# A change to a kernel

A Trainium2 kernel in raw Bass. Each change is traced through the code before it is run; then its result is given, and at the end why.

## The inputs

From the reference program:

~~~python
kernel_name = 'mk_flamingo_gated_d1_seqx_r4_070a16'
~~~

The reference program's inputs, by name, type and shape:

~~~text
x: float32 [16, 112, 256]
ctx_1024: float32 [16, 375, 256]
mask_BxS2_if0: int32 [16, 375]
g_xattn: float32 [1]
g_ffn: float32 [1]
L0_xattn_Wq: float32 [256, 256]
L0_xattn_Wk: float32 [256, 256]
L0_xattn_Wv: float32 [256, 256]
L0_xattn_Wo: float32 [256, 256]
L0_xattn_bo: float32 [256]
L0_ffn_ln_w: float32 [256]
L0_ffn_ln_b: float32 [256]
L0_ffn_router_w: float32 [256, 8]
L0_ffn_gate_w: float32 [8, 256, 512]
L0_ffn_up_w: float32 [8, 256, 512]
L0_ffn_down_w: float32 [8, 512, 256]
L0_ffn_sh_gate: float32 [256, 512]
L0_ffn_sh_up: float32 [256, 512]
L0_ffn_sh_down: float32 [512, 256]
~~~

## The kernel

This version passes the check below. Parts that the changes do not touch are left out, as marked.

~~~python
from contextlib import ExitStack
import concourse.bass as bass
from concourse import mybir
F32 = mybir.dt.float32
BF16 = mybir.dt.bfloat16
I32 = mybir.dt.int32
U32 = mybir.dt.uint32
ALU = mybir.AluOpType
ACT = mybir.ActivationFunctionType
AX = mybir.AxisListType
B, S, D = 16, 112, 256
NK = 375
H, HD = 16, 16
E, FF = 8, 512
EPS = 1e-5
P = 128
T = B * S
KC = D // P
FC = FF // P
KEY_CHUNKS = [(0, 128), (128, 128), (256, NK - 256)]
HH = H // 2
PARTS = 3
K_PARTS = [0, 1, 2, 0, 1, 0]
Q_PARTS = [0, 0, 0, 1, 1, 2]
NPAIR = len(K_PARTS)
ROWS = NPAIR * HD
SHIFT_ROWS = 2
STACK = ROWS + SHIFT_ROWS
VW = HD + 1
HQ = HH * S
NB = 4 * S // 32
G, GB = 4, 4
GT = GB * S
TILES = (T + E * (P - 1)) // P
XROW = D + 1
NOBODY = 1 << 20
def build(nc, x, ctx, g_xattn, g_ffn, Wq, Wk, Wv, Wo, bo, ln_w, ln_b, router_w, gate_w, up_w, down_w,
          sh_gate, sh_up, sh_down, out):
    stack = ExitStack()
    with stack:
        def sem(name):
            return stack.enter_context(nc.semaphore(name))
        def sb(name, shape, dt=F32, scope=stack):
            return scope.enter_context(nc.sbuf_tensor(name, shape, dt))
        def bank(name, n=1):
            return stack.enter_context(nc.psum_tensor(name, [P, n * 512], F32))
        def need(eng, s, count):
            if not (isinstance(count, int) and count <= 0):
# ... lines 49 to 62 stand in the diff
        su = sb("su", [P, KC, FF])
        sd = sb("sd", [P, FC, D])
        rw = sb("rw", [P, KC, E])
# ... lines 66 to 68 left out
        gates = sb("gates", [P, 2])
# ... lines 70 to 77 left out
        negmax = sb("negmax", [S, H])
        mparts = sb("mparts", [S, H, SHIFT_ROWS], BF16)
        lower = sb("lower", [S, S])
        ones = sb("ones", [S, P])
# ... lines 82 to 110 stand in the diff
        scaled = sb("scaled", [P, NB, 32], scope=s1)
# ... lines 112 to 117 stand in the diff
        xe = sb("xe", [S, B, XROW], scope=s2)
        silu = [sb(f"silu{p}", [P, GT], scope=s2) for p in range(2)]
        hT = sb("hT", [P, FC, GT], scope=s2)
# ... lines 121 to 127 left out
        before = sb("before", [S, B + 1, E], scope=s2)
# ... lines 129 to 142 left out
        gact = sb("gact", [P, FF], scope=s2)
        hrow = sb("hrow", [P, FF], scope=s2)
        hrT = sb("hrT", [P, FC, P], scope=s2)
# ... lines 146 to 156 stand in the diff
        w2_in = sem("w2_in")
# ... lines 158 to 175 stand in the diff
        xn_ok, xt_done, xt_ok = sem("xn_ok"), sem("xt_done"), sem("xt_ok")
# ... lines 177 to 184 stand in the diff
        mt_done, mt_ok = sem("mt_done"), sem("mt_ok")
        sc_done, exp_ok, pv_done = sem("sc_done"), sem("exp_ok"), sem("pv_done")
        turned_ok, rec_ok, scaled_ok, att_ok = sem("turned_ok"), sem("rec_ok"), sem("scaled_ok"), sem("att_ok")
        wo_done, x2_ok = sem("wo_done"), sem("x2_ok")
        const_ok, s2_init, s2_fill = sem("const_ok"), sem("s2_init"), sem("s2_fill")
# ... lines 190 to 208 left out
        def stats(ve, first):
# ... lines 210 to 213 left out
            nc.vector.tensor_tensor(tmp[:, cols], me, mo, ALU.subtract).then_inc(lnv, 1)
            nc.vector.tensor_tensor(var[:, cols], ve_, vo, ALU.add).then_inc(lnv, 1)
            ve.wait_ge(lnv, first + 3)
# ... lines 217 to 219 left out
            ve.wait_ge(lnv, first + 6)
            nc.vector.scalar_tensor_tensor(out=var[:, cols], in0=tmp[:, cols], scalar=0.25, in1=var[:, cols],
# ... lines 222 to 227 stand in the diff
                src = ctx[bass.ds(b, 1)]
                sp.dma_start(cin[p][:, 0:2, :], src[:, 0:256, :].rearrange("a (c p) d -> p (a c) d", p=P))\
# ... lines 230 to 290 stand in the diff
                    sp.dma_start(kst[p][row:row + n * HD, hh * HH * NK:(hh + 1) * HH * NK],
                                 src[:, 0:n].rearrange("a t d e k -> (a t d) (e k)")).then_inc(k_in[p][hh], 16)
                    row += n * HD
# ... lines 294 to 312 stand in the diff
                sp.dma_start(out_rows[:, bass.ds(GB * g, GB), :], xall[:, bass.ds(GB * g, GB), :]).then_inc(resid_out, 16)
            def load_rows(t, p):
                need(sp, xst_done, t - 1)
                need(sp, who_ok, t - 1)
                sp.dma_start(xs[p][:, :], xs_dram[bass.ds(t * P, P), :]).then_inc(xs_in[p], 16)
            sp.wait_ge(scat, 16 * B)
# ... lines 319 to 325 left out
        def _(pe):
            def tr(out_, in_, n):
                return nc.tensor.transpose(out_, in_, ident[0:n, 0:n])
# ... lines 329 to 338 left out
            for g in range(4):
                for o in range(KC):
                    mm = tr((b3, b4)[g // 2][:, (g % 2) * D + o * P:(g % 2) * D + (o + 1) * P],
                            woX[:, o, g].rearrange("p j two d -> p (j two d)"), P)
# ... lines 343 to 382 stand in the diff
                    if bb == 0:
                        need(pe, xt_ok, i)
                    for k in range(KC):
# ... lines 386 to 398 left out
                project_q(0, o)
# ... lines 400 to 412 stand in the diff
                need(pe, x2_ok, b - 2 + hh)
                for h in range(HH):
                    hd = hh * HH + h
                    mm = nc.tensor.transpose(b7.bitcast(BF16)[ROWS:STACK, h * S:(h + 1) * S], mparts[:, hd, :],
                                             identb[0:S, 0:S])
                mm.then_inc(mt_done, 1)
            def scores(b, p, hh, c):
                n = 6 * b + 3 * hh + c
# ... lines 421 to 437 stand in the diff
                        for j in range(4):
                            h = 4 * g + j
                            col = (2 * hh + g) * S
                            mm = nc.tensor.matmul(b6[32 * j:32 * j + VW, col:col + S], vst[p][0:n, c, hh * HH + h, :],
                                                  pT[hh][0:n, c, h * S:(h + 1) * S], start=(c == 0), stop=(c == 2))
                mm.then_inc(pv_done, 1)
            def output(b, turns):
                pe.wait_ge(att_ok, b + 1)
                pe.wait_ge(mt_ok, turns)
                for g in range(4):
# ... lines 448 to 487 stand in the diff
                pe.wait_ge(xfb_ok, g + 1)
                need(pe, y_ok, 2 * g - 2)
                for k in range(KC):
# ... lines 491 to 516 left out
            def down(g, last=False):
                pe.wait_ge(h_ok, FC * g + FC)
                for j in range(2):
# ... lines 520 to 524 left out
                    for i in range(2):
                        for f in range(FC):
                            at = (2 * j + i) * S
# ... lines 528 to 616 left out
        def _(act):
            def copy(o, i_, scale=1.0):
                return nc.scalar.activation(o, i_, ACT.Copy, scale=scale)
# ... lines 620 to 628 left out
            copy(wvT[:, :, :].rearrange("p k d -> p (k d)"), b1).then_inc(wT_ok, 1)
            act.wait_ge(wT_done, 3)
            for ko in range(4):
# ... lines 632 to 666 stand in the diff
                act.wait_ge(xt_done, 2 * i + 2)
                copy(xnT[:, :, bass.ds(2 * S * i, 2 * S)], b6[:, 0:4 * S].rearrange("p (k n) -> p k n", k=KC))\
                    .then_inc(xt_ok, 1)
            def q_part(g, o):
                act.wait_ge(qmm, 2 * g + o + 1)
                need(act, q_out[o], 16 * NPAIR * g)
                copy(qp[o][:, 0, :], (b0, b1)[o][:, 0:GT]).then_inc(q1_ok, 1)
# ... lines 674 to 683 left out
            def exps(b, hh, c):
                n = KEY_CHUNKS[c][1]
                act.wait_ge(sc_done, 6 * b + 3 * hh + c + 1)
# ... lines 687 to 708 stand in the diff
                act.wait_ge(q_out[p], 16 * NPAIR * G)
# ... lines 710 to 720 stand in the diff
            def silu_chunk(g, f):
# ... lines 722 to 724 left out
                nc.scalar.activation(silu[f % 2][:, :], (b3, b5)[f % 2][:, 0:GT], ACT.Silu).then_inc(silu_ok, 1)
# ... lines 726 to 751 left out
            tile(TILES - 1, last=True)
        @block.vector
        def _(ve):
# ... lines 755 to 761 stand in the diff
                last = nc.vector.tensor_copy(woX[:, o, :, :, 0, :], wraw[:, 3, o, :].rearrange("p (g j d) -> p g j d", g=4, j=4))
            last.then_inc(wox_ok, 1)
# ... lines 764 to 801 stand in the diff
                need(ve, xt_done, b - 1)
                nc.vector.tensor_scalar(xn[p][:, :], xall[:, bass.ds(b, 1), :].rearrange("p a n -> p (a n)"),
                                        mean[:, bass.ds(b, 1)], rstd[:, bass.ds(b, 1)],
                                        ALU.subtract, ALU.mult).then_inc(xn_ok, 1)
# ... lines 806 to 812 left out
            def q_rest(g, o):
                ve.wait_ge(q1_ok, 2 * g + o + 1)
                need(ve, q3_ok, 2 * g - 1 + o)
                nc.vector.tensor_tensor(qr[o][:, :], (b0, b1)[o][:, 0:GT], qp[o][:, 0, :], ALU.subtract).then_inc(qr_ok, 1)
            for o in range(2):
                q_rest(0, o)
# ... lines 819 to 831 stand in the diff
                ve.wait_ge(red, 16 * b + (hh + 1) * HH)
                need(ve, mt_done, 2 * b + hh - 1)
                nc.vector.tensor_copy(mparts[:, own, 0], negmax[:, own]).then_inc(mp1, 1)
                ve.wait_ge(mp1, 2 * b + hh + 1)
                nc.vector.tensor_tensor(mparts[:, own, 1], negmax[:, own], mparts[:, own, 0], ALU.subtract)\
                    .then_inc(mp_ok, 1)
            def turn_out(b):
                ve.wait_ge(pv_done, 2 * b + 2)
                need(ve, scaled_ok, b)
                nc.vector.transpose(turned[:, :, :].rearrange("p a n -> p (a n)"), b6[:, 0:4 * S]).then_inc(turned_ok, 1)
                ve.wait_ge(turned_ok, b + 1)
                nc.vector.reciprocal(rec[:, :], turned[:, :, HD]).then_inc(rec_ok, 1)
# ... lines 844 to 847 left out
            def add_attention(b):
                ve.wait_ge(wo_done, b + 1)
                xb = xall[:, bass.ds(b, 1), :].rearrange("p a n -> p (a n)")
                nc.vector.scalar_tensor_tensor(out=xb, in0=b7[0:S, 0:D], scalar=tanhs[0:S, 0:1], in1=xb,
# ... lines 852 to 886 stand in the diff
            def normalise(g):
                need(ve, base_ok, g)
                for i in range(GB):
                    b = bass.ds(GB * g + i, 1)
                    nc.vector.tensor_scalar(xn2[:, i, :], xall[:, b, :].rearrange("p a n -> p (a n)"), mean[:, b], rstd[:, b],
                                            ALU.subtract, ALU.mult).then_inc(xn2_ok, 1)
# ... lines 893 to 1039 left out
        def _(pool):
# ... lines 1041 to 1044 left out
            nc.gpsimd.memset(woX[:, :, :, :, :, :], 0.0).then_inc(fill_ok, 1)
            nc.gpsimd.memset(zrow[:, 0:D], 0.0).then_inc(fill_ok, 1)
            nc.gpsimd.memset(zrow[:, D:XROW].bitcast(I32), NOBODY).then_inc(fill_ok, 1)
            nc.gpsimd.memset(mhalf[:, :], -0.5).then_inc(fill_ok, 1)
            nc.gpsimd.memset(ones[:, :], 1.0).then_inc(fill_ok, 1)
            pool.wait_ge(fill_ok, 5)
            nc.gpsimd.affine_select(out=lower[:, :], in_=ones[:, 0:S], compare_op=ALU.is_gt, fill=0.0, base=0,
                                    pattern=[[1, S]], channel_multiplier=-1).then_inc(const_ok, 1)
# ... lines 1053 to 1067 stand in the diff
            pool.wait_ge(rs_ok, 1)
            nc.gpsimd.tensor_tensor(rstd[:, :], tmp[:, :], mhalf[:, :], ALU.pow).then_inc(rs_ok, 1)
            def q_parts(g, o):
                pool.wait_ge(q2_ok, 2 * g + o + 1)
                nc.gpsimd.tensor_tensor(qp[o][:, 2, :], qr[o][:, :], qp[o][:, 1, :], ALU.subtract).then_inc(q3_ok, 1)
            for o in range(2):
                q_parts(0, o)
# ... lines 1075 to 1088 stand in the diff
            pool.wait_ge(tb_ok, 1)
            pool.wait_ge(xn_ok, B)
            nc.gpsimd.tensor_tensor(xall[:, :, :], xall[:, :, :], bo_b[:, None, :].broadcast_to([S, B, D]),
                                    ALU.add).then_inc(xb_ok, 1)
            def scale_out(b):
                pool.wait_ge(rec_ok, b + 1)
# ... lines 1095 to 1103 stand in the diff
                nc.gpsimd.memset(resid[p][:, :], 0.0).then_inc(s2_fill, 1)
# ... lines 1105 to 1176 left out
~~~

## The check

Each version is built for the chip and then run in the instruction-level simulator with its race detector on. The run must end, and the outputs must be finite and agree with the reference within bounds. A version can fail by a data race, a semaphore race, a deadlock, NaN or inf, wrong values, a read of memory that it has not written, or a refusal by the build. The simulator fills memory that was never written with NaN and refuses most reads of bytes that still belong to an earlier tile. The race detector takes semaphore waits and drains, with what follows from them, as order. Queue order serves between TensorE's matmuls and transposes, except in the row-tile case below; on another engine it does not order a compute instruction's write after an earlier compute instruction's read, whatever the distance. It also counts as data races, when nothing orders them, two engines on one PSUM bank and 32-partition quadrant, reads included; two matmuls from different row tiles of one tiling mode into one bank and quadrant; and two Pool instructions in which different Q7 cores both read or both write the same 16 partitions, the cores being counted from each operand's start partition. A wait on an engine's compute instruction covers its earlier compute instructions. Most reads of SBUF or PSUM bytes last written under another tensor's name are refused, padding included.

## Change 1, to the kernel above

~~~diff
--- before.py
+++ after.py
@@ -49,14 +49,12 @@
                 eng.wait_ge(s, count)
         k_dram = nc.dram_tensor("k_parts_dram", [B, 2, PARTS, HD, HH, NK], BF16).ap()
         q_dram = nc.dram_tensor("q_parts_dram", [B, 2, NPAIR, HD, HH, S], BF16).ap()
-        v_dram = nc.dram_tensor("v_dram", [B, P, 3 * H * VW], F32).ap()
         xs_dram = nc.dram_tensor("sorted_rows_dram", [TILES * P, XROW], F32).ap()
         resid_dram = nc.dram_tensor("resid_dram", [T, D], F32).ap()
         ident = sb("ident", [P, P])
         identb = sb("identb", [P, P], BF16)
         woT = sb("woT", [P, 4, D])
         xall = sb("xall", [S, B, D])
-        eg = sb("eg", [P, E, KC, FF])
         eu = sb("eu", [P, E, KC, FF])
         ed = sb("ed", [P, E, FC, D])
         sg = sb("sg", [P, KC, FF])
@@ -82,29 +80,26 @@
         iota_e = sb("iota_e", [S, E])
         iota_t = sb("iota_t", [P, TILES])
         start_t = sb("start_t", [P, TILES])
+        s1 = ExitStack()
+        cin = [sb(f"cin{p}", [P, 3, D], scope=s1) for p in range(2)]
+        ctxT = [sb(f"ctxT{p}", [P, KC, NK + 1], scope=s1) for p in range(2)]
+        kp = sb("kp", [P, 2, PARTS, NK], BF16, scope=s1)
+        kr = sb("kr", [P, 2, NK], scope=s1)
+        vst = [sb(f"vst{p}", [P, 3, H, VW], scope=s1) for p in range(2)]
+        wkT = sb("wkT", [P, KC, D], scope=s1)
+        wvT = sb("wvT", [P, KC, D], scope=s1)
+        zrow = sb("zrow", [P, XROW], scope=s1)
+        kst = [sb(f"kst{p}", [STACK, H * NK + 16], BF16, scope=s1) for p in range(2)]
+        qst = [sb(f"qst{p}", [STACK, H * S], BF16, scope=s1) for p in range(2)]
         s0 = ExitStack()
-        cin = [sb(f"cin{p}", [P, 3, D], scope=s0) for p in range(2)]
-        ctxT = [sb(f"ctxT{p}", [P, KC, NK + 1], scope=s0) for p in range(2)]
-        kp = [sb(f"kp{p}", [P, 2, PARTS, NK], BF16, scope=s0) for p in range(2)]
-        kr = [sb(f"kr{p}", [P, 2, NK], scope=s0) for p in range(2)]
-        vg = [sb(f"vg{p}", [P, 3, H, VW], scope=s0) for p in range(2)]
         wqT = sb("wqT", [P, KC, D], scope=s0)
-        wkT = sb("wkT", [P, KC, D], scope=s0)
-        wvT = sb("wvT", [P, KC, D], scope=s0)
-        zrow = sb("zrow", [P, XROW], scope=s0)
-        s0a = ExitStack()
-        wraw = sb("wraw", [P, 4, KC, D], scope=s0a)
-        woX = sb("woX", [P, KC, 4, 4, 2, HD], scope=s0a)
-        s0a.close()
+        wraw = sb("wraw", [P, 4, KC, D], scope=s0)
+        woX = sb("woX", [P, KC, 4, 4, 2, HD], scope=s0)
         xn = [sb(f"xn{p}", [S, D], scope=s0) for p in range(2)]
         xnT = sb("xnT", [P, KC, T], scope=s0)
         qp = [sb(f"qp{p}", [P, PARTS, GT], BF16, scope=s0) for p in range(2)]
         qr = [sb(f"qr{p}", [P, GT], scope=s0) for p in range(2)]
         s0.close()
-        s1 = ExitStack()
-        kst = [sb(f"kst{p}", [STACK, H * NK + 16], BF16, scope=s1) for p in range(2)]
-        qst = [sb(f"qst{p}", [STACK, H * S], BF16, scope=s1) for p in range(2)]
-        vst = [sb(f"vst{p}", [P, 3, H, VW], scope=s1) for p in range(2)]
         pT = [sb(f"pT{hh}", [P, 3, HQ], scope=s1) for hh in range(2)]
         turned = sb("turned", [P, NB, 32], scope=s1)
         rec = sb("rec", [P, NB], scope=s1)
@@ -112,6 +107,7 @@
         att = sb("att", [P, 4 * S], scope=s1)
         s1.close()
         s2 = ExitStack()
+        eg = sb("eg", [P, E, KC, FF], scope=s2)
         xn2 = sb("xn2", [S, GB, D], scope=s2)
         xf = sb("xf", [S, GB, D], scope=s2)
         xfT = sb("xfT", [P, KC, T], scope=s2)
@@ -146,11 +142,10 @@
         resid = [sb(f"resid{p}", [P, D], scope=s2) for p in range(2)]
         orow = [sb(f"orow{p}", [P, D], scope=s2) for p in range(2)]
         s2.close()
-        pair = [bank("pairA", 2), bank("pairB", 2)]
-        single = [bank(f"single{n}") for n in range(4)]
-        b0, b1 = pair[0][:, 0:512], pair[0][:, 512:1024]
-        b2, b3 = pair[1][:, 0:512], pair[1][:, 512:1024]
-        b4, b5, b6, b7 = (s[:, :] for s in single)
+        pair = bank("pair", 2)
+        single = [bank(f"single{n}") for n in range(2, 8)]
+        b0, b1 = pair[:, 0:512], pair[:, 512:1024]
+        b2, b3, b4, b5, b6, b7 = (s[:, :] for s in single)
         ident_z, ident_ok, identb_ok = sem("ident_z"), sem("ident_ok"), sem("identb_ok")
         fill_ok = sem("fill_ok")
         w_in = sem("w_in")
@@ -158,18 +153,10 @@
         x_in, small_in, sh_in = sem("x_in"), sem("small_in"), sem("sh_in")
         exp_in = sem("exp_in")
         zero_out = sem("zero_out")
-        ones_v = sem("ones_v")
+        ones_v, turn_base = sem("ones_v"), sem("turn_base")
         wox_ok = sem("wox_ok")
         wT_done, wT_ok = sem("wT_done"), sem("wT_ok")
         woT_done, woT_ok = sem("woT_done"), sem("woT_ok")
-        cin_in = [sem(f"cin_in{p}") for p in range(2)]
-        ct_done = sem("ct_done")
-        ct_a, ct_v = sem("ct_a"), sem("ct_v")
-        kmm, vmm = sem("kmm"), sem("vmm")
-        k1_ok, kr_ok, k2_ok, k3_ok = sem("k1_ok"), sem("kr_ok"), sem("k2_ok"), sem("k3_ok")
-        v_a, v_v = sem("v_a"), sem("v_v")
-        k_out = [sem(f"k_out{p}") for p in range(2)]
-        v_out = [sem(f"v_out{p}") for p in range(2)]
         st_ok = sem("st_ok")
         lnv = sem("lnv")
         rs_ok = sem("rs_ok")
@@ -177,8 +164,14 @@
         qmm, q1_ok, qr_ok, q2_ok, q3_ok = sem("qmm"), sem("q1_ok"), sem("qr_ok"), sem("q2_ok"), sem("q3_ok")
         q_out = [sem(f"q_out{p}") for p in range(2)]
         tanh_ok, tb_ok, xb_ok = sem("tanh_ok"), sem("tb_ok"), sem("xb_ok")
+        cin_in = [sem(f"cin_in{p}") for p in range(2)]
+        ct_done = sem("ct_done")
+        ct_a, ct_v = sem("ct_a"), sem("ct_v")
+        kmm, vmm = sem("kmm"), sem("vmm")
+        k1_ok, kr_ok, k2_ok, k3_ok = sem("k1_ok"), sem("kr_ok"), sem("k2_ok"), sem("k3_ok")
+        v_a, v_v = sem("v_a"), sem("v_v")
+        k_out = [sem(f"k_out{o}") for o in range(2)]
         k_in = [[sem(f"k_in{p}{hh}") for hh in range(2)] for p in range(2)]
-        v_in = [sem(f"v_in{p}") for p in range(2)]
         ones_k = sem("ones_k")
         smax, red = sem("smax"), sem("red")
         mp1, mp_ok = sem("mp1"), sem("mp_ok")
@@ -222,6 +215,8 @@
                                            op0=ALU.mult, op1=ALU.add).then_inc(lnv, 1)
         STATS_STEPS = 7
         block = stack.enter_context(nc.Block())
+        def exists(b):
+            return not isinstance(b, int) or b < B
         @block.sync
         def _(sp):
             def load_ctx(b, p):
@@ -230,61 +225,29 @@
                     .then_inc(cin_in[p], 16)
                 sp.dma_start(cin[p][0:NK - 256, 2, :], src[:, 256:NK, :].rearrange("a p d -> (a p) d"))\
                     .then_inc(cin_in[p], 16)
+            def load_ctx_after(b, p):
+                sp.wait_ge(ct_done, 2 * b - 2)
+                load_ctx(b, p)
             def weight(dst, w):
                 return sp.dma_start(dst, w.rearrange("(k p) d -> p k d", p=P))
             weight(wraw[:, 0], Wk).then_inc(w_in, 16)
+            load_ctx(0, 0)
             weight(wraw[:, 1], Wv).then_inc(w_in, 16)
-            load_ctx(0, 0)
+            sp.dma_start(xall[:, :, :], x.rearrange("b s d -> s b d")).then_inc(x_in, 16)
             load_ctx(1, 1)
             weight(wraw[:, 2], Wq).then_inc(w2_in, 16)
             weight(wraw[:, 3], Wo).then_inc(w2_in, 16)
-            sp.dma_start(xall[:, :, :], x.rearrange("b s d -> s b d")).then_inc(x_in, 16)
             for dst, src in ((bo_b, bo), (lnw, ln_w), (lnb, ln_b)):
                 sp.dma_start(dst[:, :], src.rearrange("(a d) -> a d", a=1).broadcast_to([S, D])).then_inc(small_in, 16)
-            sp.dma_start(gates[:, 0:1], g_xattn.rearrange("(a d) -> a d", a=1).broadcast_to([P, 1]))\
-                .then_inc(small_in, 16)
-            sp.dma_start(gates[:, 1:2], g_ffn.rearrange("(a d) -> a d", a=1).broadcast_to([P, 1]))\
-                .then_inc(small_in, 16)
-            sp.wait_ge(fill_ok, 3)
-            for t in range(TILES):
-                sp.dma_start(xs_dram[t * P:(t + 1) * P, :], zrow[:, :]).then_inc(zero_out, 16)
-            def store_and_load(b, p, i, load):
-                sp.wait_ge(k3_ok, b + 1)
-                sp.dma_start(k_dram[bass.ds(b, 1)].rearrange("a h t d e k -> (d e) (a h t) k"),
-                             kp[p][:, :, :, :].rearrange("p h t k -> p (h t) k")).then_inc(k_out[p], 16)
-                sp.wait_ge(v_a, b + 1)
-                sp.wait_ge(v_v, b + 1)
-                sp.dma_start(v_dram[bass.ds(b, 1)].rearrange("a p n -> (a p) n"),
-                             vg[p][:, :, :, :].rearrange("p c h w -> p (c h w)")).then_inc(v_out[p], 16)
-                if load:
-                    sp.wait_ge(ct_done, 2 * b + 2)
-                    load_ctx(b + 2, p)
-            with sp.Fori(0, B // 2 - 1) as i:
-                for p in range(2):
-                    store_and_load(2 * i + p, p, i, True)
-                for dst, w in ((eg, gate_w), (eu, up_w), (ed, down_w)):
-                    sp.dma_start(dst[:, bass.ds(i, 1), :, :],
-                                 w[bass.ds(i, 1)].rearrange("e (k p) f -> p e k f", p=P)).then_inc(exp_in, 16)
-            for b in (B - 2, B - 1):
-                store_and_load(b, b % 2, B // 2 - 1, False)
-            for dst, w in ((eg, gate_w), (eu, up_w), (ed, down_w)):
-                sp.dma_start(dst[:, E - 1], w[E - 1].rearrange("(k p) f -> p k f", p=P)).then_inc(exp_in, 16)
-            for dst, w in ((sg, sh_gate), (su, sh_up), (sd, sh_down), (rw, router_w)):
-                weight(dst[:, :, :], w).then_inc(sh_in, 16)
-            with sp.Fori(0, G) as g:
-                for o in range(2):
-                    sp.wait_ge(q3_ok, 2 * g + o + 1)
-                    for j, part in enumerate(Q_PARTS):
-                        dst = q_dram[bass.ds(GB * g, GB), o, j].rearrange("b d e q -> (d e) b q")
-                        sp.dma_start(dst, qp[o][:, part, :].rearrange("p (b q) -> p b q", q=S))\
-                            .then_inc(q_out[o], 16)
-            for p in range(2):
-                sp.wait_ge(k_out[p], 16 * B // 2)
-                sp.wait_ge(v_out[p], 16 * B // 2)
-                sp.wait_ge(q_out[p], 16 * NPAIR * G)
-            sp.wait_ge(zero_out, 16 * TILES)
-            def load_kq(b, p, hh):
+            for n, gate in enumerate((g_xattn, g_ffn)):
+                sp.dma_start(gates[:, n:n + 1], gate.rearrange("(a d) -> a d", a=1).broadcast_to([P, 1])).then_inc(small_in, 16)
+            def store_keys(b, o):
+                sp.wait_ge(k3_ok, 2 * b + o + 1)
+                sp.dma_start(k_dram[bass.ds(b, 1), o].rearrange("a t d e k -> (d e) (a t) k"), kp[:, o, :, :])\
+                    .then_inc(k_out[o], 16)
+            def load_stack(b, p, hh):
                 need(sp, sc_done, 6 * b - 12 + 3 * hh + 3)
+                sp.wait_ge(k_out[hh], 16 * b + 16)
                 src = k_dram[bass.ds(b, 1), hh]
                 row = 0
                 for n in (3, 2, 1):
@@ -294,19 +257,57 @@
                 sp.dma_start(qst[p][0:ROWS, hh * HQ:(hh + 1) * HQ],
                              q_dram[bass.ds(b, 1), hh].rearrange("a t d e q -> (a t d) (e q)"))\
                     .then_inc(k_in[p][hh], 16)
-            def load_v(b, p):
-                need(sp, pv_done, 2 * b - 2)
-                sp.dma_start(vst[p][:, :, :, :].rearrange("p c h w -> p (c h w)"),
-                             v_dram[bass.ds(b, 1)].rearrange("a p n -> (a p) n")).then_inc(v_in[p], 16)
-            def load_batch(b, p):
-                load_kq(b, p, 0)
-                load_kq(b, p, 1)
-                load_v(b, p)
-            load_batch(0, 0)
-            load_batch(1, 1)
-            with sp.Fori(1, B // 2) as i:
-                load_batch(2 * i, 0)
-                load_batch(2 * i + 1, 1)
+            store_keys(0, 0)
+            store_keys(0, 1)
+            load_ctx_after(2, 0)
+            for g in range(G):
+                for o in range(2):
+                    sp.wait_ge(q3_ok, 2 * g + o + 1)
+                    for j, part in enumerate(Q_PARTS):
+                        dst = q_dram[GB * g:GB * g + GB, o, j].rearrange("b d e q -> (d e) b q")
+                        sp.dma_start(dst, qp[o][:, part, :].rearrange("p (b q) -> p b q", q=S)).then_inc(q_out[o], 16)
+                if g == 0:
+                    store_keys(1, 0)
+                    store_keys(1, 1)
+                    load_ctx_after(3, 1)
+            for o in range(2):
+                sp.wait_ge(q_out[o], 16 * NPAIR * G)
+            for hh in range(2):
+                load_stack(0, 0, hh)
+            for hh in range(2):
+                load_stack(1, 1, hh)
+            sp.wait_ge(fill_ok, 3)
+            with sp.Fori(0, TILES) as t:
+                sp.dma_start(xs_dram[bass.ds(t * P, P), :], zrow[:, :]).then_inc(zero_out, 16)
+            def batch(b, p):
+                if exists(b + 2):
+                    store_keys(b + 2, 0)
+                    store_keys(b + 2, 1)
+                    load_stack(b + 2, p, 0)
+                    load_stack(b + 2, p, 1)
+                if exists(b + 4):
+                    load_ctx_after(b + 4, p)
+            def expert(e):
+                for dst, w in ((eu, up_w), (ed, down_w)):
+                    sp.dma_start(dst[:, bass.ds(e, 1), :, :],
+                                 w[bass.ds(e, 1)].rearrange("e (k p) f -> p e k f", p=P)).then_inc(exp_in, 16)
+            batch(0, 0)
+            batch(1, 1)
+            with sp.Fori(1, B // 2 - 2) as i:
+                batch(2 * i, 0)
+                expert(i - 1)
+                batch(2 * i + 1, 1)
+            for b in range(B - 4, B):
+                batch(b, b % 2)
+            for e in range(B // 2 - 3, E):
+                expert(e)
+            for dst, w in ((sg, sh_gate), (su, sh_up), (sd, sh_down), (rw, router_w)):
+                weight(dst[:, :, :], w).then_inc(sh_in, 16)
+            sp.wait_ge(x2_ok, B)
+            sp.wait_ge(zero_out, 16 * TILES)
+            with sp.Fori(0, E) as e:
+                sp.dma_start(eg[:, bass.ds(e, 1), :, :],
+                             gate_w[bass.ds(e, 1)].rearrange("e (k p) f -> p e k f", p=P)).then_inc(exp_in, 16)
             out_rows = resid_dram.rearrange("(b s) d -> s b d", s=S)
             with sp.Fori(0, G) as g:
                 sp.wait_ge(y_ok, 2 * g + 2)
@@ -343,40 +344,44 @@
             mm.then_inc(woT_done, 1)
             pe.wait_ge(wT_ok, 3)
             pe.wait_ge(woT_ok, 2)
-            def turn_ctx(b, p, i):
-                pe.wait_ge(cin_in[p], 32 * i + 32)
-                for k in range(KC):
-                    need(pe, (ct_a, ct_v)[k], b)
-                    for c, (k0, n) in enumerate(KEY_CHUNKS):
-                        mm = tr((b0, b1)[k][:, k0:k0 + n], cin[p][0:n, c, k * P:(k + 1) * P], n)
-                    mm.then_inc(ct_done, 1)
-            def project(b, p):
+            def turn_ctx(b, p, i, k):
+                if k == 0:
+                    pe.wait_ge(cin_in[p], 32 * i + 32)
+                need(pe, (v_a, v_v)[k], min(b, 1) if isinstance(b, int) and b < 3 else b - 1)
+                for c, (k0, n) in enumerate(KEY_CHUNKS):
+                    mm = tr((b4, b5)[k][:, k0:k0 + n], cin[p][0:n, c, k * P:(k + 1) * P], n)
+                mm.then_inc(ct_done, 1)
+            def project_k(b, p, o):
                 pe.wait_ge(ct_a, b + 1)
                 pe.wait_ge(ct_v, b + 1)
-                for o in range(2):
-                    need(pe, kr_ok, 2 * b - 2 + o + 1)
+                need(pe, kr_ok, 2 * b - 2 + o + 1)
+                for k in range(KC):
+                    mm = nc.tensor.matmul((b4, b5)[o][:, 0:NK], wkT[:, k, o * P:(o + 1) * P], ctxT[p][:, k, 0:NK],
+                                          start=(k == 0), stop=(k == KC - 1))
+                mm.then_inc(kmm, 1)
+            def project_v(b, p, chunks, keys):
+                o = chunks[0] // 2
+                need(pe, kr_ok, keys)
+                for c in chunks:
+                    k0, n = KEY_CHUNKS[c]
                     for k in range(KC):
-                        mm = nc.tensor.matmul((b2, b3)[o][:, 0:NK], wkT[:, k, o * P:(o + 1) * P], ctxT[p][:, k, 0:NK],
-                                              start=(k == 0), stop=(k == KC - 1))
-                    mm.then_inc(kmm, 1)
-                need(pe, v_a, b)
-                need(pe, v_v, b)
-                for c, (k0, n) in enumerate(KEY_CHUNKS):
-                    for k in range(KC):
-                        mm = nc.tensor.matmul((b4, b5)[c // 2][0:n, (c % 2) * D:(c % 2 + 1) * D],
+                        mm = nc.tensor.matmul((b4, b5)[o][0:n, (c % 2) * D:(c % 2 + 1) * D],
                                               ctxT[p][:, k, k0:k0 + n], wvT[:, k, :],
                                               start=(k == 0), stop=(k == KC - 1))
-                    if c > 0:
-                        mm.then_inc(vmm, 1)
-            turn_ctx(0, 0, 0)
-            turn_ctx(1, 1, 0)
-            project(0, 0)
-            with pe.Fori(1, B // 2) as i:
-                turn_ctx(2 * i, 0, i)
-                project(2 * i - 1, 1)
-                turn_ctx(2 * i + 1, 1, i)
-                project(2 * i, 0)
-            project(B - 1, 1)
+                mm.then_inc(vmm, 1)
+            for k in range(KC):
+                turn_ctx(0, 0, 0, k)
+            for o in range(2):
+                project_k(0, 0, o)
+            for o, chunks in enumerate(((0, 1), (2,))):
+                project_v(0, 0, chunks, 1 + o)
+            for k in range(KC):
+                turn_ctx(1, 1, 0, k)
+            for o in range(2):
+                project_k(1, 1, o)
+            for k in range(KC):
+                need(pe, kr_ok, 3 + k)
+                turn_ctx(2, 0, 1, k)
             def turn_x(i):
                 for bb in range(2):
                     pe.wait_ge(xn_ok, 2 * i + bb + 1)
@@ -400,13 +405,13 @@
             with pe.Fori(1, G) as g:
                 for o in range(2):
                     project_q(g, o)
-            def max_scores(b, p, hh, heads):
+            def max_scores(b, p, heads):
                 for h in heads:
-                    n = 16 * b + hh * HH + h
-                    need(pe, red, n - 1)
-                    hd = hh * HH + h
-                    nc.tensor.matmul((b4, b5)[h % 2][0:S, 0:NK], qst[p][0:ROWS, hd * S:(hd + 1) * S],
-                                     kst[p][0:ROWS, hd * NK:(hd + 1) * NK], start=True, stop=True).then_inc(smax, 1)
+                    if h % HH == 0:
+                        pe.wait_ge(k_in[p][h // HH], 32 * (b - p) + 64)
+                    need(pe, red, 16 * b + h - 1)
+                    nc.tensor.matmul((b2, b3)[h % 2][0:S, 0:NK], qst[p][0:ROWS, h * S:(h + 1) * S],
+                                     kst[p][0:ROWS, h * NK:(h + 1) * NK], start=True, stop=True).then_inc(smax, 1)
             def turn_max(b, p, hh):
                 pe.wait_ge(mp_ok, 2 * b + hh + 1)
                 need(pe, mt_ok, 2 * b + hh)
@@ -421,17 +426,18 @@
                 k0 = KEY_CHUNKS[c][0]
                 if c == 0:
                     pe.wait_ge(mt_ok, 2 * b + hh + 1)
-                need(pe, exp_ok, n - 1)
+                need(pe, exp_ok, n)
                 for h in range(HH):
                     hd = hh * HH + h
                     at = (h // 4) * 512 + (h % 4) * S
-                    mm = nc.tensor.matmul(pair[(3 * hh + c) % 2][:, at:at + S], kst[p][:, hd * NK + k0:hd * NK + k0 + P],
+                    mm = nc.tensor.matmul(pair[:, at:at + S], kst[p][:, hd * NK + k0:hd * NK + k0 + P],
                                           qst[p][:, hd * S:(hd + 1) * S], start=True, stop=True)
                 mm.then_inc(sc_done, 1)
             def values(b, p, hh):
                 pe.wait_ge(exp_ok, 6 * b + 3 * hh + 3)
                 if hh == 0:
-                    pe.wait_ge(v_in[p], 8 * (b - p) + 16)
+                    pe.wait_ge(v_a, b + 1)
+                    pe.wait_ge(v_v, b + 1)
                     need(pe, turned_ok, b)
                 for g in range(2):
                     for c, (_, n) in enumerate(KEY_CHUNKS):
@@ -448,40 +454,55 @@
                     mm = nc.tensor.matmul(b7[0:S, 0:D], att[:, g * S:(g + 1) * S], woT[:, g, :],
                                           start=(g == 0), stop=(g == 3))
                 mm.then_inc(wo_done, 1)
-            def loaded(b, p, hh):
-                pe.wait_ge(k_in[p][hh], 32 * (b - p) + 64)
-            HEADS = [(0, 1, 2), (3, 4, 5), (6, 7)]
-            def batch(b, p, first=False, last=False):
-                for hh in range(2):
-                    for c in range(3):
-                        scores(b, p, hh, c)
-                        if not last:
-                            if c == 0:
-                                loaded(b + 1, 1 - p, hh)
-                            max_scores(b + 1, 1 - p, hh, HEADS[c])
-                        if c == 0 and hh == 0:
-                            turn_max(b, p, 1)
-                        if c == 0 and hh == 1 and not last:
-                            turn_max(b + 1, 1 - p, 0)
-                    if hh == 0 and not first:
-                        values(b - 1, 1 - p, 1)
-                    if hh == 1:
-                        values(b, p, 0)
-                        if not first:
-                            output(b - 1, 2 * b + 2 if last else 2 * b + 3)
+            def batch(b, p, i, first=False):
+                nxt = exists(b + 1)
+                keys = 2 * b + 5 if exists(b + 2) else 2 * B - 1
+                scores(b, p, 0, 0)
+                if nxt:
+                    max_scores(b + 1, 1 - p, (0, 1, 2))
+                turn_max(b, p, 1)
+                if not first:
+                    values(b - 1, 1 - p, 1)
+                if exists(b + 2):
+                    project_k(b + 2, p, 0)
+                scores(b, p, 0, 1)
+                if nxt:
+                    max_scores(b + 1, 1 - p, (3, 4, 5))
+                if exists(b + 2):
+                    project_k(b + 2, p, 1)
+                scores(b, p, 0, 2)
+                if nxt:
+                    max_scores(b + 1, 1 - p, (6, 7))
+                    project_v(b + 1, 1 - p, (0, 1), keys)
+                scores(b, p, 1, 0)
+                if nxt:
+                    max_scores(b + 1, 1 - p, (8, 9, 10))
+                    turn_max(b + 1, 1 - p, 0)
+                    project_v(b + 1, 1 - p, (2,), keys + 1)
+                scores(b, p, 1, 1)
+                if nxt:
+                    max_scores(b + 1, 1 - p, (11, 12, 13))
+                values(b, p, 0)
+                if exists(b + 3):
+                    turn_ctx(b + 3, 1 - p, i + 1 + p, 0)
+                scores(b, p, 1, 2)
+                if nxt:
+                    max_scores(b + 1, 1 - p, (14, 15))
+                if exists(b + 3):
+                    turn_ctx(b + 3, 1 - p, i + 1 + p, 1)
+                if not first:
+                    output(b - 1, 2 * b + 3 if nxt else 2 * B)
             pe.wait_ge(ones_k, 4)
-            for hh in range(2):
-                loaded(0, 0, hh)
-                max_scores(0, 0, hh, range(HH))
-                if hh == 0:
-                    turn_max(0, 0, 0)
-            batch(0, 0, first=True)
-            batch(1, 1)
-            with pe.Fori(1, B // 2 - 1) as i:
-                batch(2 * i, 0)
-                batch(2 * i + 1, 1)
-            batch(B - 2, 0)
-            batch(B - 1, 1, last=True)
+            pe.wait_ge(turn_base, 1)
+            max_scores(0, 0, range(H))
+            turn_max(0, 0, 0)
+            batch(0, 0, 0, first=True)
+            batch(1, 1, 0)
+            with pe.Fori(1, B // 2 - 2) as i:
+                batch(2 * i, 0, i)
+                batch(2 * i + 1, 1, i)
+            for b in range(B - 4, B):
+                batch(b, b % 2, b // 2)
             values(B - 1, 1, 1)
             output(B - 1, 2 * B)
             def turn_xf(g):
@@ -632,35 +653,34 @@
                 o_, i_ = by_dim(wqT, b2)
                 mm = copy(o_[:, ko], i_[:, ko], scale=HD ** -0.5)
             mm.then_inc(wT_ok, 1)
-            def ctx_batch(b, p):
+            def put_ctx(b, p):
                 act.wait_ge(ct_done, 2 * b + 1)
                 need(act, vmm, 2 * b - 2)
-                copy(ctxT[p][:, 0, 0:NK], b0[:, 0:NK]).then_inc(ct_a, 1)
-            def parts_batch(b, p, i):
-                need(act, k_out[p], 16 * i)
-                for o in range(2):
-                    act.wait_ge(kmm, 2 * b + o + 1)
-                    copy(kp[p][:, o, 0, :], (b2, b3)[o][:, 0:NK]).then_inc(k1_ok, 1)
+                copy(ctxT[p][:, 0, 0:NK], b4[:, 0:NK]).then_inc(ct_a, 1)
+            def first_part(b, o):
+                act.wait_ge(kmm, 2 * b + o + 1)
+                need(act, k_out[o], 16 * b)
+                copy(kp[:, o, 0, :], (b4, b5)[o][:, 0:NK]).then_inc(k1_ok, 1)
+            def second_part(b, o):
+                act.wait_ge(kr_ok, 2 * b + o + 1)
+                copy(kp[:, o, 1, :], kr[:, o, :]).then_inc(k2_ok, 1)
+            def put_values(b, p):
                 act.wait_ge(vmm, 2 * b + 1)
-                need(act, v_out[p], 16 * i)
-                if isinstance(b, int) and b == 0:
-                    act.wait_ge(ones_v, 2)
-                copy(vg[p][:, 0:2, :, 0:HD], b4.rearrange("p (c h d) -> p c h d", c=2, h=H)).then_inc(v_a, 1)
-                act.wait_ge(kr_ok, 2 * b + 2)
-                copy(kp[p][:, :, 1, :], kr[p][:, :, :]).then_inc(k2_ok, 1)
-            ctx_batch(0, 0)
-            ctx_batch(1, 1)
-            parts_batch(0, 0, 0)
-            ctx_batch(2, 0)
-            parts_batch(1, 1, 0)
-            with act.Fori(1, B // 2 - 1) as i:
-                ctx_batch(2 * i + 1, 1)
-                parts_batch(2 * i, 0, i)
-                ctx_batch(2 * i + 2, 0)
-                parts_batch(2 * i + 1, 1, i)
-            ctx_batch(B - 1, 1)
-            parts_batch(B - 2, 0, B // 2 - 1)
-            parts_batch(B - 1, 1, B // 2 - 1)
+                need(act, pv_done, 2 * b - 2)
+                copy(vst[p][:, 0:2, :, 0:HD], b4.rearrange("p (c h d) -> p c h d", c=2, h=H)).then_inc(v_a, 1)
+            put_ctx(0, 0)
+            for o in range(2):
+                first_part(0, o)
+            act.wait_ge(ones_v, 2)
+            put_values(0, 0)
+            for o in range(2):
+                second_part(0, o)
+            put_ctx(1, 1)
+            for o in range(2):
+                first_part(1, o)
+            for o in range(2):
+                second_part(1, o)
+            put_ctx(2, 0)
             act.wait_ge(small_in, 80)
             nc.scalar.activation(tanhs[:, :], gates[:, :], ACT.Tanh).then_inc(tanh_ok, 1)
             with act.Fori(0, B // 2) as i:
@@ -687,22 +707,34 @@
                 if c == 0:
                     need(act, pv_done, 2 * b - 1 + hh)
                 nc.scalar.activation(pT[hh][0:n, c, :].rearrange("p (a n) -> p a n", a=2),
-                                     pair[(3 * hh + c) % 2][0:n, :].rearrange("p (a n) -> p a n", a=2)[:, :, 0:4 * S],
+                                     pair[0:n, :].rearrange("p (a n) -> p a n", a=2)[:, :, 0:4 * S],
                                      ACT.Exp).then_inc(exp_ok, 1)
             def put_max(b, p, hh):
                 act.wait_ge(mt_done, 2 * b + hh + 1)
                 need(act, sc_done, 6 * b - 12 + 3 * hh + 3)
                 copy(qst[p][ROWS:STACK, hh * HQ:(hh + 1) * HQ], b7.bitcast(BF16)[ROWS:STACK, 0:HQ])\
                     .then_inc(mt_ok, 1)
-            def batch(b, p, last=False):
+            def batch(b, p):
+                nxt = exists(b + 1)
                 exps(b, 0, 0)
                 put_max(b, p, 1)
+                if exists(b + 2):
+                    first_part(b + 2, 0)
                 exps(b, 0, 1)
+                if exists(b + 2):
+                    second_part(b + 2, 0)
+                    first_part(b + 2, 1)
                 exps(b, 0, 2)
+                if exists(b + 2):
+                    second_part(b + 2, 1)
+                if nxt:
+                    put_values(b + 1, 1 - p)
                 exps(b, 1, 0)
-                if not last:
+                if nxt:
                     put_max(b + 1, 1 - p, 0)
                 exps(b, 1, 1)
+                if exists(b + 3):
+                    put_ctx(b + 3, 1 - p)
                 exps(b, 1, 2)
             act.wait_ge(q3_ok, 2 * G)
             for p in range(2):
@@ -710,11 +742,11 @@
             put_max(0, 0, 0)
             batch(0, 0)
             batch(1, 1)
-            with act.Fori(1, B // 2 - 1) as i:
+            with act.Fori(1, B // 2 - 2) as i:
                 batch(2 * i, 0)
                 batch(2 * i + 1, 1)
-            batch(B - 2, 0)
-            batch(B - 1, 1, last=True)
+            for b in range(B - 4, B):
+                batch(b, b % 2)
             def put_xf(g):
                 act.wait_ge(xft_done, 2 * g + 1)
                 copy(xfT[:, 0, bass.ds(GT * g, GT)], b0[:, 0:GT]).then_inc(xft_a, 1)
@@ -755,7 +787,7 @@
             ve.wait_ge(ident_ok, 1)
             nc.vector.tensor_copy(identb[:, :], ident[:, :]).then_inc(identb_ok, 1)
             for p in range(2):
-                nc.vector.memset(vg[p][:, :, :, :], 1.0).then_inc(ones_v, 1)
+                nc.vector.memset(vst[p][:, :, :, :], 1.0).then_inc(ones_v, 1)
             ve.wait_ge(w2_in, 32)
             ve.wait_ge(fill_ok, 3)
             for o in range(KC):
@@ -764,38 +796,34 @@
             ve.wait_ge(woT_done, 1)
             for n in range(2):
                 nc.vector.tensor_copy(woT[:, 2 * n:2 * n + 2, :].rearrange("p g d -> p (g d)"), (b3, b4)[n]).then_inc(woT_ok, 1)
-            def ctx_batch(b, p):
+            def put_ctx(b, p):
                 ve.wait_ge(ct_done, 2 * b + 2)
                 need(ve, vmm, 2 * b - 2)
-                nc.vector.tensor_copy(ctxT[p][:, 1, 0:NK], b1[:, 0:NK]).then_inc(ct_v, 1)
-            def parts_batch(b, p, i):
-                for o in range(2):
-                    ve.wait_ge(k1_ok, 2 * b + o + 1)
-                    if o == 0:
-                        need(ve, k3_ok, b - 1)
-                    nc.vector.tensor_tensor(kr[p][:, o, :], (b2, b3)[o][:, 0:NK], kp[p][:, o, 0, :], ALU.subtract)\
-                        .then_inc(kr_ok, 1)
+                nc.vector.tensor_copy(ctxT[p][:, 1, 0:NK], b5[:, 0:NK]).then_inc(ct_v, 1)
+            def rest(b, o):
+                ve.wait_ge(k1_ok, 2 * b + o + 1)
+                need(ve, k3_ok, 2 * b - 1 + o)
+                nc.vector.tensor_tensor(kr[:, o, :], (b4, b5)[o][:, 0:NK], kp[:, o, 0, :], ALU.subtract).then_inc(kr_ok, 1)
+            def put_values(b, p):
                 ve.wait_ge(vmm, 2 * b + 2)
-                need(ve, v_out[p], 16 * i)
+                need(ve, pv_done, 2 * b - 2)
                 n = KEY_CHUNKS[2][1]
-                nc.vector.tensor_copy(vg[p][0:n, 2, :, 0:HD], b5[0:n, 0:D].rearrange("p (h d) -> p h d", h=H)).then_inc(v_v, 1)
+                nc.vector.tensor_copy(vst[p][0:n, 2, :, 0:HD], b5[0:n, 0:D].rearrange("p (h d) -> p h d", h=H)).then_inc(v_v, 1)
+            def statistics(b):
                 nc.vector.bn_stats(st[:, bass.ds(b, 1), :].rearrange("p a n -> p (a n)"),
                                    xall[:, bass.ds(b, 1), :].rearrange("p a n -> p (a n)")).then_inc(st_ok, 1)
-            ctx_batch(0, 0)
-            ctx_batch(1, 1)
+            put_ctx(0, 0)
+            for o in range(2):
+                rest(0, o)
+            ve.wait_ge(ones_v, 2)
+            put_values(0, 0)
+            put_ctx(1, 1)
+            for o in range(2):
+                rest(1, o)
+            put_ctx(2, 0)
             ve.wait_ge(x_in, 16)
-            ve.wait_ge(ones_v, 2)
-            parts_batch(0, 0, 0)
-            ctx_batch(2, 0)
-            parts_batch(1, 1, 0)
-            with ve.Fori(1, B // 2 - 1) as i:
-                ctx_batch(2 * i + 1, 1)
-                parts_batch(2 * i, 0, i)
-                ctx_batch(2 * i + 2, 0)
-                parts_batch(2 * i + 1, 1, i)
-            ctx_batch(B - 1, 1)
-            parts_batch(B - 2, 0, B // 2 - 1)
-            parts_batch(B - 1, 1, B // 2 - 1)
+            for b in range(B):
+                statistics(b)
             ve.wait_ge(st_ok, B)
             stats(ve, 0)
             def norm_x(b, p):
@@ -819,13 +847,12 @@
             with ve.Fori(1, G) as g:
                 for o in range(2):
                     q_rest(g, o)
-            def maxima(b, hh, heads=range(HH)):
+            def maxima(b, heads):
                 for h in heads:
-                    ve.wait_ge(smax, 16 * b + hh * HH + h + 1)
-                    if h == 0:
-                        need(ve, mp_ok, 2 * b + hh)
-                    hd = hh * HH + h
-                    nc.vector.tensor_reduce(negmax[:, hd:hd + 1], (b4, b5)[h % 2][0:S, 0:NK], AX.X, ALU.max,
+                    ve.wait_ge(smax, 16 * b + h + 1)
+                    if h % HH == 0:
+                        need(ve, mp_ok, 2 * b - 1 + h // HH)
+                    nc.vector.tensor_reduce(negmax[:, h:h + 1], (b2, b3)[h % 2][0:S, 0:NK], AX.X, ALU.max,
                                             negate=True).then_inc(red, 1)
             def split_max(b, hh):
                 own = slice(hh * HH, (hh + 1) * HH)
@@ -852,35 +879,44 @@
                                                op0=ALU.mult, op1=ALU.add).then_inc(x2_ok, 1)
                 ve.wait_ge(x2_ok, b + 1)
                 nc.vector.bn_stats(st[:, bass.ds(b, 1), :].rearrange("p a n -> p (a n)"), xb).then_inc(st_ok, 1)
-            def batch(b, first=False, last=False):
-                if not last:
-                    maxima(b + 1, 0)
+            def batch(b, p, first=False):
+                nxt = exists(b + 1)
+                if nxt:
+                    maxima(b + 1, (0, 1, 2))
+                if not first:
+                    turn_out(b - 1)
+                if exists(b + 2):
+                    rest(b + 2, 0)
+                if nxt:
+                    maxima(b + 1, (3, 4, 5))
+                if exists(b + 2):
+                    rest(b + 2, 1)
+                if nxt:
+                    maxima(b + 1, (6, 7))
                     split_max(b + 1, 0)
                 if not first:
-                    turn_out(b - 1)
-                if not last:
-                    maxima(b + 1, 1, range(4))
-                if not first:
                     turn_back(b - 1)
-                if not last:
-                    maxima(b + 1, 1, range(4, HH))
+                if nxt:
+                    maxima(b + 1, (8, 9, 10))
+                    put_values(b + 1, 1 - p)
+                    maxima(b + 1, (11, 12, 13, 14, 15))
                     split_max(b + 1, 1)
+                if exists(b + 3):
+                    put_ctx(b + 3, 1 - p)
                 if not first:
                     add_attention(b - 1)
-            nc.vector.memset(b6, 0.0).then_inc(ones_v, 1)
-            ve.wait_ge(ones_v, 3)
-            maxima(0, 0)
+            nc.vector.memset(b6, 0.0).then_inc(turn_base, 1)
+            maxima(0, range(H))
             split_max(0, 0)
-            maxima(0, 1)
             split_max(0, 1)
             ve.wait_ge(xb_ok, 1)
-            batch(0, first=True)
-            batch(1)
-            with ve.Fori(1, B // 2 - 1) as i:
-                batch(2 * i)
-                batch(2 * i + 1)
-            batch(B - 2)
-            batch(B - 1, last=True)
+            batch(0, 0, first=True)
+            batch(1, 1)
+            with ve.Fori(1, B // 2 - 2) as i:
+                batch(2 * i, 0)
+                batch(2 * i + 1, 1)
+            for b in range(B - 4, B):
+                batch(b, b % 2)
             turn_out(B - 1)
             turn_back(B - 1)
             add_attention(B - 1)
@@ -1053,15 +1089,18 @@
             for dst, first, step, n in ((iota_e, E, 1, E), (iota_t, 0, 1, TILES), (start_t, 0, P, TILES)):
                 nc.gpsimd.iota(dst[:, :], pattern=[[step, n]], base=first, channel_multiplier=0,
                                allow_small_or_imprecise_dtypes=True).then_inc(const_ok, 1)
-            def parts_batch(b, p, i):
-                pool.wait_ge(k2_ok, b + 1)
-                nc.gpsimd.tensor_tensor(kp[p][:, :, 2, :], kr[p][:, :, :], kp[p][:, :, 1, :], ALU.subtract)\
-                    .then_inc(k3_ok, 1)
-            parts_batch(0, 0, 0)
-            parts_batch(1, 1, 0)
-            with pool.Fori(1, B // 2) as i:
-                parts_batch(2 * i, 0, i)
-                parts_batch(2 * i + 1, 1, i)
+            pool.wait_ge(const_ok, 4)
+            for p in range(2):
+                need(pool, ones_k, 2 * p)
+                nc.gpsimd.memset(kst[p][ROWS:STACK, :], 1.0).then_inc(ones_k, 1)
+                nc.gpsimd.memset(kst[p][0:ROWS, H * NK:H * NK + 16], 0.0).then_inc(ones_k, 1)
+            pool.wait_ge(ones_k, 4)
+            def third_part(b, o):
+                pool.wait_ge(k2_ok, 2 * b + o + 1)
+                nc.gpsimd.tensor_tensor(kp[:, o, 2, :], kr[:, o, :], kp[:, o, 1, :], ALU.subtract).then_inc(k3_ok, 1)
+            for b in range(2):
+                for o in range(2):
+                    third_part(b, o)
             pool.wait_ge(lnv, STATS_STEPS)
             pool.wait_ge(fill_ok, 4)
             nc.gpsimd.tensor_scalar(tmp[:, :], var[:, :], EPS, 1.0, ALU.add, ALU.mult).then_inc(rs_ok, 1)
@@ -1075,14 +1114,6 @@
             with pool.Fori(1, G) as g:
                 for o in range(2):
                     q_parts(g, o)
-            for p in range(2):
-                pool.wait_ge(q_out[p], 16 * NPAIR * G)
-                pool.wait_ge(k_out[p], 16 * B // 2)
-                pool.wait_ge(v_out[p], 16 * B // 2)
-            pool.wait_ge(zero_out, 16 * TILES)
-            for p in range(2):
-                nc.gpsimd.memset(kst[p][ROWS:STACK, :], 1.0).then_inc(ones_k, 1)
-                nc.gpsimd.memset(kst[p][0:ROWS, H * NK:H * NK + 16], 0.0).then_inc(ones_k, 1)
             pool.wait_ge(ones_k, 4)
             pool.wait_ge(tanh_ok, 1)
             nc.gpsimd.tensor_scalar(bo_b[:, :], bo_b[:, :], tanhs[0:S, 0:1], 0.0, ALU.mult, ALU.add).then_inc(tb_ok, 1)
@@ -1095,9 +1126,20 @@
                 need(pool, att_ok, b)
                 nc.gpsimd.tensor_tensor(scaled[:, :, :], turned[:, :, :], rec[:, :, None].broadcast_to([P, NB, 32]),
                                         ALU.mult).then_inc(scaled_ok, 1)
-            scale_out(0)
-            with pool.Fori(1, B) as b:
-                scale_out(b)
+            def batch(b):
+                if exists(b + 2):
+                    third_part(b + 2, 0)
+                scale_out(b - 1)
+                if exists(b + 2):
+                    third_part(b + 2, 1)
+            for o in range(2):
+                third_part(2, o)
+            batch(1)
+            with pool.Fori(2, B - 2) as b:
+                batch(b)
+            for b in (B - 2, B - 1):
+                batch(b)
+            scale_out(B - 1)
             pool.wait_ge(x2_ok, B)
             nc.gpsimd.iota(xe[:, :, D].bitcast(I32), pattern=[[S, B]], base=0, channel_multiplier=1).then_inc(s2_fill, 1)
             for p in range(2):
~~~

### Trace

1. Hunks in order.
   - v_dram is gone. eg moves to scope s2.
   - s1 now opens first, holding cin, ctxT, single kp/kr, vst, wkT, wvT, zrow, kst, qst. s0 nests in it, and pT, turned, rec, scaled, att reuse s0's bytes.
   - PSUM: one score pair b0/b1; b2/b3 take the maxima; b4/b5 take context turns, K and V.
   - Semaphores: turn_base is new; v_in and v_out are dropped; k_out is now per half.
   - SP: keys stored per half, stacks loaded two batches ahead, eg loaded last.
   - PE, ACT, DVE, Pool: K/V work for later batches moves inside the attention batches. Pool's kst memsets move early and its zero_out wait goes.

2. Space.
   - s1 prefix: cin 6144, ctxT 6016, kp 4500, kr 3000, vst 6528, wkT+wvT 4096, zrow 1028, kst 24064, qst 7168, about 62.5 KB.
   - s0 adds 39,680 and the later part only 26,936, so the peak is about 102 KB.
   - Printed permanent tensors (xall 16384, eu and ed 65536, sg/su/sd 12288, woT 4096, small ones) give about 100 KB. The left-out ones are `bo_b`, `lnw` and `lnb` besides small statistics and constants. The Trainium skill's SBUF page gives about 208 KiB usable (212,992 bytes), so roughly 10 KB remain for them. The exact total cannot be formed.
   - s2 plus eg is the same sum as before.

3. Are s0's bytes reused safely? pT covers wqT, wraw, woX, xn and part of xnT; turned to att lie in xnT. ACT writes pT after `act.wait_ge(q3_ok, 2 * G)`, both q_out totals and sc_done, which follows every PE read. DVE's turned waits pv_done, and Pool's scaled waits rec_ok. Each is written before it is read. Closed.

4. Does eg overwrite live bytes? It covers cin through zrow and the start of kst[0]. SP waits `x2_ok, B` (all PE, ACT and DVE attention work) and `zero_out, 16 * TILES` (zrow's readers). kp's last DMA reads were waited by `sp.wait_ge(k_out[hh], 16 * b + 16)` at b=15. exp_in still totals 24 × 16: eu/ed for experts 0..4 in the loop, then 5, 6, 7, and eg 8 times.

5. Startup on b4/b5.
   - turn_ctx(0) writes b4/b5. project_k(0) waits ct_a 1 and ct_v 1. project_v(0) waits kr_ok 1, then 2.
   - turn_ctx(1) waits v_a 1 / v_v 1. project_k(1) waits ct_a 2, ct_v 2. turn_ctx(2) waits kr_ok 3, 4 and cin_in[0] 64; that load waits ct_done 2.
   - rest(1,0) waits k3_ok 1. first_part(1,0) waits k_out[0] 16, whose store SP issues before any q wait. No cycle.

6. Steady batch b on b4/b5.
   - project_k(b+2,·) follows ct_a and ct_v b+3. project_v(b+1) waits kr_ok 2b+5 and 2b+6, which are rest(b+2,0) and rest(b+2,1). turn_ctx(b+3,k) waits v_a / v_v b+2, which is put_values(b+1).
   - put_ctx(b+3) needs vmm 2b+4, the end of project_v(b+1), before overwriting ctxT[1-p].
   - vst[p] waits pv_done 2b-2, the end of values(b-2,1).

7. Tail: does project_v(15) in batch 14 overtake put_values(14)? No turn_ctx stands between them, and keys = 31 is already met. For ACT, scores(14,·,0,0) needs exp_ok 84, and those exps follow put_values(14) in ACT's order. For DVE, max_scores(15,·) needs red counts past DVE's put_values(14), since its maxima(14, 11..15) come later. A wait on an engine's compute instruction covers its earlier compute instructions. Closed.

8. Scores pair. `need(pe, exp_ok, n)` frees both banks before every chunk. The first write follows the turn_max mp_ok wait, after DVE's q_rest, and mt_ok 1, after ACT's q_part.

9. Deadlock walk in batch b.
   - PE: scores00, maxima 0-2, turn_max(b,1), values(b-1,1), project_k0. Of PE's work, ACT's first_part(b+2,0) needs only these; it also waits for `k_out[0]`, from the store of batch b+1. DVE's turn_out(b-1) needs pv_done 2b, already issued, then rest(b+2,0).
   - max_scores h=5 needs the h=3 reduction, after rest(·,0), whose inputs precede it. rest(·,1) needs project_k1, issued after heads 3-5; heads 3-5 are reduced before rest(·,1).
   - turn_back(b-1) waits Pool's scale_out, behind third_part(b+2,0), which needs ACT's second_part after exps01; these have no later PE input.
   - put_ctx(b+3) on ACT precedes exps12, and turn_ctx k=0 precedes scores12. output(b-1) waits mt_ok 2b+3, from put_max(b+1,0).
   - No cycle appears.

10. Single kp/kr reuse. first_part(b,o) waits `k_out[o], 16 * b`, after store b-1 and hence after kr, k2 and k3 of that half. rest waits k3_ok 2b-1+o, which frees kr[:, o]. Pool's third_part follows k2_ok. k_out never has two stores in flight per half.

11. Stacks and counters.
   - k_in[p][hh] grows 64 per load; the wait 32(b-p)+64 gives 64 for b=0, 128 for b=2, 512 for b=14. load_stack(b+2,p,hh) needs sc_done 6b+3+3hh.
   - scores(b,0,2), head 7, reads 9 columns of the hh=1 half: loaded before max_scores head 8, and not rewritten before sc_done 6b+6.
   - cin_in index i+1+p: b=2i gives i+1, b=2i+1 gives i+2, both (b+3)//2. Loops cover b = 2..11 and the tail 12..15, with b+4 at most 15.

12. negmax and b7. Head 0 of b+1 waits mp_ok 2b+1, head 8 waits 2b+2. turn_max(b+1,1) waits x2_ok b, so b7 has been read. b6's memset signals turn_base, PE waits it before values, and pv_done orders DVE's later read.

13. Pool memsets. kst rows 96:98 start at partition 96 on core 0; rows 0:96 touch other partitions. The p=1 pair waits ones_k 2, and the 128-partition third_part waits ones_k 4. The DMA loads use columns below 6000, the pad begins at 6000. Clean.

14. Removed Pool wait: `pool.wait_ge(zero_out, 16 * TILES)` also ordered Pool's later scatter into xs_dram after the zero fill. SP now holds the only printed wait. The scatter's own waits are in the left-out lines, so this neither closes nor fails on what is printed. If nothing orders the two DRAM writes, they are a data race.

15. Weighing. Banks, counters, aliasing and the queue walk close as far as the lines are printed. The riskiest new access on those lines is project_v(15) into b4 after put_values(14), closed by `need(pe, exp_ok, n)` and the red waits. What remains is the xs_dram ordering in unseen lines; it would be a data race. The forecast is a pass, with that reservation.

Verdict before the run: it passes the check (chance of passing: 69 in 100).

### Result

The version passed the check.

## Why change 1 passed

A near version failed with a data race:

~~~text
RaceCondition: Serialization hazard (Pool instruction with Q7 core 6 writing SBUF partitions 96-111 then Pool instruction with Q7 core 0 writing SBUF partitions 96-111): the earlier instruction is Pool instruction #30 and engine Pool is only synchronized with Pool instructions through #28 when the current instruction issues; two Q7 cores both reading, or both writing, the same 16 SBUF partitions at the same time can corrupt data and hang the Pool engine (seen on trn2 hardware). Make the Pool engine wait for the earlier instruction's completion before it issues the current one.
Earlier instruction:
[cut]
~~~

From that version to this one (the hunks that bear on the fault; 3 others are left out):

~~~diff
--- before.py
+++ after.py
@@ -90,4 +90,6 @@
         wvT = sb("wvT", [P, KC, D], scope=s1)
         zrow = sb("zrow", [P, XROW], scope=s1)
+        kst = [sb(f"kst{p}", [STACK, H * NK + 16], BF16, scope=s1) for p in range(2)]
+        qst = [sb(f"qst{p}", [STACK, H * S], BF16, scope=s1) for p in range(2)]
         s0 = ExitStack()
         wqT = sb("wqT", [P, KC, D], scope=s0)
@@ -104,6 +106,4 @@
         scaled = sb("scaled", [P, NB, 32], scope=s1)
         att = sb("att", [P, 4 * S], scope=s1)
-        kst = [sb(f"kst{p}", [STACK, H * NK + 16], BF16, scope=s1) for p in range(2)]
-        qst = [sb(f"qst{p}", [STACK, H * S], BF16, scope=s1) for p in range(2)]
         s1.close()
         s2 = ExitStack()
@@ -1090,4 +1090,10 @@
                 nc.gpsimd.iota(dst[:, :], pattern=[[step, n]], base=first, channel_multiplier=0,
                                allow_small_or_imprecise_dtypes=True).then_inc(const_ok, 1)
+            pool.wait_ge(const_ok, 4)
+            for p in range(2):
+                need(pool, ones_k, 2 * p)
+                nc.gpsimd.memset(kst[p][ROWS:STACK, :], 1.0).then_inc(ones_k, 1)
+                nc.gpsimd.memset(kst[p][0:ROWS, H * NK:H * NK + 16], 0.0).then_inc(ones_k, 1)
+            pool.wait_ge(ones_k, 4)
             def third_part(b, o):
                 pool.wait_ge(k2_ok, 2 * b + o + 1)
@@ -1109,7 +1115,4 @@
                 for o in range(2):
                     q_parts(g, o)
-            for p in range(2):
-                nc.gpsimd.memset(kst[p][ROWS:STACK, :], 1.0).then_inc(ones_k, 1)
-                nc.gpsimd.memset(kst[p][0:ROWS, H * NK:H * NK + 16], 0.0).then_inc(ones_k, 1)
             pool.wait_ge(ones_k, 4)
             pool.wait_ge(tanh_ok, 1)
~~~

The easiest place to break is Pool's memset of `kst[p][ROWS:STACK, :]`. It starts at partition 96, so core 0 writes there, while a full-height Pool operand that starts at 0 has core 6 write 96-111. The deciding rule comes from the check and the message: two cores may not both write one 16-partition group without a completion wait or a drain between them. The Trainium skill's GPSIMD page likewise says consecutive Pool instructions are no barrier between cores.

In this version `pool.wait_ge(const_ok, 4)` covers the affine_select and the three iotas before the first memset. `need(pool, ones_k, 2 * p)` separates the two pairs. `pool.wait_ge(ones_k, 4)` precedes the 128-partition `third_part`.

The near version ran the memsets straight after `q_parts`, with no wait. Instruction #30 is likely the eighth `q_parts`. Its input passed `need(ve, q3_ok, 2 * g - 1 + o)`, which is 6 for g=3, o=1. That proves only the sixth complete, two instructions back, which matches "through #28".

The original kernel had the memsets late too, but behind Pool's `q_out` waits, which imply that all q3 work is done. Placing kst and qst before s0 keeps their bytes clear of the q buffers, so the memsets can run early.

The trace in hindsight. The forecast was right. Step 13 decided it. It put the row 96 memset on core 0 and used the ones_k 2 and ones_k 4 waits. It left out `pool.wait_ge(const_ok, 4)`, which orders the memset after the affine_select and the three iotas (1 + 3 = 4 increments; two of the iotas are 128 partitions high, and `iota_e` and `lower` are 112), so that risk was closed only in part. Step 15 called `project_v(15)` the riskiest access instead.

Step 2's total and step 14's xs_dram ordering rested on left-out lines. The pass settles both for the build and the simulator: the tensors fit, and no race on xs_dram was reported. The result also settles the queue walk of step 9 and the bank order of steps 5 to 8 in the simulator. The chip was not run.

To carry over. When a Pool instruction whose operand starts at a nonzero partition is moved, count its cores from that start and check for a completion wait or a drain against the Pool instructions before and after its new place, not only the nearest. A removed DMA wait may have been the one that ordered them.
